# A change to a kernel

A Trainium2 kernel in Tile. Each change is traced through the code before it is run; then its result is given, and at the end why.

## The inputs

The reference program's inputs, by name, type and shape:

~~~text
x: float32 [8, 512, 1024]
ctx_2048: float32 [8, 512, 1024]
g_xattn: float32 [1]
g_ffn: float32 [1]
L0_xattn_Wi: float32 [3072, 16]
L0_xattn_bi: float32 [16]
L0_xattn_Wf: float32 [3072, 16]
L0_xattn_bf: float32 [16]
L0_xattn_ln_scale: float32 [1024]
L0_ffn_router_w: float32 [16, 1024]
L0_ffn_gate_w: float32 [16, 1024, 512]
L0_ffn_up_w: float32 [16, 1024, 512]
L0_ffn_down_w: float32 [16, 512, 1024]
L0_ffn_shared_gate_w: float32 [1024, 1024]
L0_ffn_shared_up_w: float32 [1024, 1024]
L0_ffn_shared_down_w: float32 [1024, 1024]
~~~

## The kernel

This version passes the check below. Parts that the changes do not touch are left out, as marked.

~~~python
from collections import deque
from contextlib import ExitStack
import concourse.bass as bass
import concourse.tile as tile
from concourse import mybir
from concourse._compat import with_exitstack
from concourse.masks import make_identity
F32 = mybir.dt.float32
I32 = mybir.dt.int32
U32 = mybir.dt.uint32
AF = mybir.ActivationFunctionType
ALU = mybir.AluOpType
AX = mybir.AxisListType
PSUM = bass.MemoryType.PSUM
DRAM = bass.MemoryType.DRAM
P = 128
S = 512
D = 1024
NH = 16
DH = 64
NE = 16
F = 512
NS = S // P
NC = D // P
NFC = F // P
LN_EPS = 1e-5
# ... lines 27 to 35 stand in the diff
FIRST = 4
@with_exitstack
def flamingo_layer(
    ctx: ExitStack,
    tc: tile.TileContext,
    x: bass.AP,
    ctx_in: bass.AP,
    g_xattn: bass.AP,
    g_ffn: bass.AP,
# ... lines 45 to 53 left out
    sh_gate_w: bass.AP,
    sh_up_w: bass.AP,
    sh_down_w: bass.AP,
    out: bass.AP,
):
    nc = tc.nc
    B = x.shape[0]
    T = B * S
    NT = T // P
# ... lines 63 to 69 stand in the diff
        ap = ap.unsqueeze(axis)
        shape = list(ap.shape)
        shape[axis] = n
        return ap.to_broadcast(shape)
    const = ctx.enter_context(tc.tile_pool(name="const", bufs=1))
    dram = ctx.enter_context(tc.tile_pool(name="dram", bufs=1, space=DRAM))
    ident = const.tile([P, P], F32, name="ident")
    make_identity(nc, ident)
    mhalf = const.tile([P, NH], F32, name="mhalf")
# ... lines 79 to 85 left out
    x1_d = [dram.tile([P, D], F32, name=f"x1_d{i}") for i in range(NT - 4 * HELD)]
    yT_d = [dram.tile([P, NC * P], F32, name=f"yT_d{i}") for i in range(NT)]
    y_d = dram.tile([T, D], F32, name="y_d")
# ... lines 89 to 91 left out
    wtop_d = dram.tile([2 * T, 1], F32, name="wtop_d")
    acc_d = dram.tile([T + P, D], F32, name="acc_d")
    def inverse_deviation(pool, mv, eps: float, shape, out_ap=None):
        ve = pool.tile(shape, F32, tag="ve", name="ve")
        nc.gpsimd.tensor_scalar(ve, mv, eps, None, ALU.add)
# ... lines 97 to 100 left out
    def row_stats(pool, row):
        st = pool.tile([P, 2, 6], F32, tag="bst", name="bst")
        for k in range(2):
            nc.vector.bn_stats(st[:, k, :], row[:, k * 512 : (k + 1) * 512])
# ... lines 105 to 107 left out
    ps = ctx.enter_context(tc.tile_pool(name="ps", bufs=2, space=PSUM))
    rs = ctx.enter_context(tc.tile_pool(name="rs", bufs=1))
    expert_of = rs.tile([P, 2, NT], F32, name="expert_of")
    slot_of = rs.tile([P, 2, NT], F32, name="slot_of")
    rank_of = rs.tile([P, 2, NT], F32, name="rank_of")
    count = rs.tile([P, NE], F32, name="count")
    nc.vector.memset(count, 0.0)
    cap = rs.tile([P, NE], F32, name="cap")
    order_i = rs.tile([1, NE], I32, name="order_i")
# ... lines 117 to 123 stand in the diff
        t = pool.tile([P, n], I32, tag="iota_i", name=name + "_i", bufs=1)
        nc.gpsimd.iota(t, pattern=[[step, n]], base=base, channel_multiplier=mult)
        o = pool.tile([P, n], F32, name=name)
        nc.gpsimd.tensor_copy(o, t)
        return o
    def one_hots(small, big, slot, col_p, col_j, rowid, i: int):
        slot_i, lo_i = (small.tile([P, 2], I32, tag=x, name=x) for x in ("slot_i", "lo_i"))
        lo, hi = (small.tile([P, 2], F32, tag=x, name=x) for x in ("lo", "hi"))
        nc.vector.tensor_copy(slot_i, slot)
        nc.vector.tensor_scalar(lo_i, slot_i, P - 1, None, ALU.bitwise_and)
        nc.vector.tensor_copy(lo, lo_i)
        nc.vector.tensor_tensor(hi, slot, lo, ALU.subtract)
        out = []
        for k in range(2):
            place = big.tile([P, P], F32, tag="place", name="place", bufs=2)
            nc.vector.tensor_scalar(place, col_p, lo[:, k : k + 1], None, ALU.is_equal)
            which = big.tile([P, col_j.shape[1]], F32, tag="which", name="which", bufs=2)
            row = rowid[:, k * NT + i : k * NT + i + 1]
            nc.vector.tensor_scalar(which, col_j, hi[:, k : k + 1], row, ALU.is_equal, ALU.mult)
            out.append((place, which))
        return out
    def rows_and_tokens(pool, found, rows, toks_, wrows):
        n = found.shape[1]
        spare = iota(pool, "spare", n, T, 0, 1)
        none, dest, second = (pool.tile([P, n], F32, name=x) for x in ("none", "dest", "second"))
        nc.vector.tensor_scalar(none, found, 0.0, None, ALU.is_equal)
        nc.vector.scalar_tensor_tensor(dest, found, -1.0, none, ALU.add, ALU.add)
        nc.vector.tensor_scalar(second, dest, float(T), -float(T), ALU.is_ge, ALU.mult)
# ... lines 152 to 156 left out
        nc.vector.tensor_copy(rows, second)
# ... lines 158 to 167 left out
    def fill(n: float = 1):
# ... lines 169 to 179 left out
    def shared_units(tiles, near=None):
        st: dict = {}
        n = len(tiles) * P
        def load_y():
# ... lines 184 to 187 left out
            for t, i in enumerate(tiles):
# ... lines 189 to 195 left out
        def chunk(k: int):
            if k == 0:
                st["hT"] = sh.tile([P, 2 * NFC, 2 * P], F32, tag="hT2", name="sh_hT")
            wg, wu = st.pop(k)
            pg = ps.tile([P, 2, 2 * P], F32, tag="g", name="pgu")
            for half, w in enumerate((wg, wu)):
# ... lines 202 to 208 left out
            nc.vector.tensor_mul(st["hT"][:, k, :n], act[:, :n], pg[:, 1, :n])
            return last.ins
        def load_row(t: int):
            st["row", t] = sh.tile([P, D], F32, tag="base", name="sh_base", bufs=2)
            nc.sync.dma_start(st["row", t], x1_d[tiles[t]])
        def project_down(t: int, half: int):
            cols = slice(half * 512, (half + 1) * 512)
            po = ps.tile([P, 512], F32, tag="o", name="pso")
            for k in range(2 * NFC):
                last = nc.tensor.matmul(
                    po, lhsT=st["hT"][:, k, t * P : (t + 1) * P], rhs=sh_down[:, k, cols],
                    start=(k == 0), stop=(k == 2 * NFC - 1),
                )
            row = st["row", t]
            nc.vector.scalar_tensor_tensor(row[:, cols], po, tgf, row[:, cols], ALU.mult, ALU.add)
            if half == 1:
                nc.sync.dma_start(acc_d[tiles[t] * P : (tiles[t] + 1) * P, :], row)
            return last.ins
        cost = len(tiles) / 2
        us = [Unit(lambda k=k: chunk(k), lambda k=k: load_chunk(k), cost) for k in range(2 * NFC)]
        for t in range(len(tiles)):
            us.append(Unit(lambda t=t: project_down(t, 0), lambda t=t: load_row(t)))
            us.append(Unit(lambda t=t: project_down(t, 1)))
# ... lines 232 to 236 left out
    sh = early.enter_context(tc.tile_pool(name="sh", bufs=1, side="right"))
    sh_down = sh.tile([P, 2 * NFC, D], F32, name="sh_down")
    streamed = ExitStack()
    sw = streamed.enter_context(tc.tile_pool(name="sw", bufs=2, side="right"))
    def stream(k: int):
        cols = slice(k * P, (k + 1) * P)
        wg = sw.tile([P, NC, P], F32, tag="swg", name="swg")
        nc.sync.dma_start(wg, sh_gate_w[:, cols].rearrange("(c p) f -> p c f", p=P))
        wu = sw.tile([P, NC, P], F32, tag="swu", name="swu")
        nc.sync.dma_start(wu, sh_up_w[:, cols].rearrange("(c p) f -> p c f", p=P))
        return wg, wu
    with ExitStack() as actx:
        ac = actx.enter_context(tc.tile_pool(name="ac", bufs=1))
        wk = actx.enter_context(tc.tile_pool(name="wk", bufs=2))
        sm = actx.enter_context(tc.tile_pool(name="sm", bufs=3))
        gt = actx.enter_context(tc.tile_pool(name="gt", bufs=2))
# ... lines 253 to 255 left out
        def load_x(i: int):
            q = toks[i] = Tok()
            b, c = i // NS, i % NS
            q.x = wk.tile([P, D], F32, tag="x", name="x_sb", bufs=3)
            nc.sync.dma_start(q.x, x[b, c * P : (c + 1) * P, :])
        def load_kv(i: int):
            q, b, c = toks[i], i // NS, i % NS
            q.kv = wk.tile([P, D], F32, tag="kv", name="kv")
# ... lines 264 to 266 left out
        w3 = wk.tile([P, 3 * NC, 32], F32, tag="sq", name="w3", bufs=1)
        nc.sync.dma_start(w3[:, :, 0:NH], wi.rearrange("(c p) h -> p c h", p=P))
        nc.scalar.dma_start(w3[:, :, NH:], wf.rearrange("(c p) h -> p c h", p=P))
        bias_i = ac.tile([NH, 1], F32, name="bias_i")
        bias_f = ac.tile([NH, 1], F32, name="bias_f")
        nc.scalar.dma_start(bias_i, bi.unsqueeze(1))
        nc.scalar.dma_start(bias_f, bf.unsqueeze(1))
        ones_p = ac.tile([P, P], F32, name="ones_p")
        nc.gpsimd.memset(ones_p, 1.0)
        ones = ones_p[:NH, :]
        before_p = ac.tile([P, P], F32, name="before_p")
        nc.gpsimd.affine_select(
            out=before_p, in_=ones_p, compare_op=ALU.is_gt, fill=0.0, base=0,
            pattern=[[1, P]], channel_multiplier=-1,
        )
        col_e = iota(ac, "col_e", NE, 0, 1, 0)
        col_p = iota(ac, "col_p", P, 0, 1, 0)
        col_j = iota(ac, "col_j", NT_, 0, P, 0)
# ... lines 285 to 290 stand in the diff
        nc.vector.memset(sums, 0.0)
        groups = ident.rearrange("p (g j) -> p j g", j=32)
        nc.vector.reduce_sum(sums[:, 0:NH], groups[:, 0:NH, :], AX.X)
        nc.vector.reduce_sum(sums[:, 32:48], groups[:, NH:, :], AX.X)
        vs = [ac.tile([P, NH, DH + 1], F32, name=f"v{k}") for k in range(2)]
        for v in vs:
            nc.gpsimd.memset(v[:, :, DH : DH + 1], 1.0)
        rows3 = [ac.tile([80, P], F32, name=f"rows{k}") for k in range(2)]
        for r in rows3:
            nc.gpsimd.memset(r, 0.0)
        state = ac.tile([P, NH // 2, 2 * (DH + 1)], F32, name="state")
        nc.gpsimd.memset(state, 0.0)
        zeros = state.rearrange("p c e -> p (c e)")
        nc.scalar.dma_start(acc_d[T : T + P, :], zeros[:, :D])
        zero80 = ac.tile([P, NT_], F32, name="zero80")
        nc.gpsimd.memset(zero80, 0.0)
        uptos = [ac.tile([P, 5, NE], F32, name=f"upto{k}") for k in range(2)]
        for upto in uptos:
            nc.gpsimd.memset(upto, 0.0)
        wgt = ac.tile([P, 2 * NC, 32], F32, name="wgt")
        rwT = ac.tile([P, NC, 32], F32, name="rwT")
# ... lines 312 to 314 left out
        def prep_router():
            nc.vector.tensor_scalar(lnsc, lnsc, tgx, None, ALU.mult)
            rw = wk.tile([NE, D], F32, tag="u", name="rw", bufs=1)
            nc.scalar.dma_start(rw, router_w)
            nc.vector.memset(rwT, 0.0)
            prw = ps.tile([P, NC, NE], F32, tag="tr", name="prw")
            for c in range(NC):
                nc.tensor.transpose(prw[:, c, :], rw[:, c * P : (c + 1) * P], ident[:NE, :NE])
            nc.scalar.copy(rwT[:, :, 0:NE], prw)
        def transposed(dst, src_of, copies):
            for half in range(2):
                pt = ps.tile([P, 4, P], F32, tag="tr", name="pt")
                for k in range(4):
                    nc.tensor.transpose(pt[:, k, :], src_of(half * 4 + k), ident)
                last = copies[half](dst[:, half * 4 : half * 4 + 4, :], pt)
            return last.ins
        def in_groups(w, moving, n):
            pp = ps.tile([P, P], F32, tag="tr", name="pp")
# ... lines 333 to 337 left out
            parts = gt.tile([P, P], F32, tag="parts", name="parts")
            nc.scalar.copy(parts, pp)
            return parts
        def normed(row, mean, rstd):
            o = wk.tile([P, D], F32, tag="row", name="row", bufs=2)
            normed.last = nc.vector.tensor_scalar(o, row, mean, rstd, ALU.subtract, ALU.mult).ins
# ... lines 344 to 349 left out
        def prep_values(i: int):
# ... lines 351 to 354 left out
            nc.vector.reduce_sum(mean, heads, AX.X)
            nc.vector.scalar_tensor_tensor(
                q.v[:, :, 0:DH], bcast(mean, 2, DH), -1.0 / DH, heads, ALU.mult, ALU.add
            )
        def prep_queries(i: int):
            q = toks[i]
            q.qT = wk.tile([P, NC, P], F32, tag="qT", name="qT")
            q.turned = transposed(q.qT, lambda c: q.xn[:, c * P : (c + 1) * P], [nc.scalar.copy] * 2)
        def prep_keys(i: int):
            q = toks[i]
            q.kT = wk.tile([P, NC, P], F32, tag="kT", name="kT")
            transposed(q.kT, lambda c: q.kv[:, c * P : (c + 1) * P], [nc.vector.tensor_copy] * 2)
        def gate_products(i: int):
            q = toks[i]
            q.parts = in_groups(wgt, lambda c: (q.qT if c < NC else q.kT)[:, c % NC, :], 2 * NC)
        def prep_gates(i: int, after=()):
            q, last, first = toks[i], i % NS == NS - 1, i % NS == 0
            pg = ps.tile([48, P], F32, tag="tr", name="pg")
            with ExitStack() as order:
                pinned(order, after)
                nc.tensor.matmul(pg, lhsT=sums, rhs=q.parts, start=True, stop=True)
            def row(name, bufs=2):
                return gt.tile([NH, P], F32, tag=name, name=name, bufs=bufs)
            f = row("f", 1)
            a, en, w = (rows3[i % 2][32 * k : 32 * k + NH, :] for k in range(3))
            nc.scalar.copy(f, pg[32:48, :])
            nc.vector.tensor_scalar(a, pg[0:NH, :], bias_i, None, ALU.add)
            nc.vector.tensor_scalar(f, f, bias_f, None, ALU.add)
            z, u, lnu, eq = (row(n, 1) for n in ("z", "u", "lnu", "eq"))
            nc.vector.scalar_tensor_tensor(z, f, -1.0, f, ALU.mult, ALU.min)
            nc.scalar.activation(z, z, AF.Exp)
            nc.vector.tensor_scalar(u, z, 1.0, None, ALU.add)
            nc.scalar.activation(lnu, u, AF.Ln)
            nc.vector.tensor_scalar(u, u, -1.0, None, ALU.add)
            nc.vector.tensor_scalar(eq, u, 0.0, None, ALU.is_equal)
# ... lines 390 to 395 left out
            nc.vector.scalar_tensor_tensor(f, f, 0.0, lnu, ALU.min, ALU.subtract)
            q.cum, q.m = row("cum"), row("m")
            before = None if first else toks[i - 1]
            nc.vector.tensor_tensor_scan(
                q.cum, ones, f, 0.0 if first else before.cum[:, P - 1 : P], ALU.mult, ALU.add
            )
            nc.vector.tensor_sub(a, a, q.cum)
            nc.vector.tensor_tensor_scan(
                q.m, a, a, LOWEST if first else before.m[:, P - 1 : P], ALU.max, ALU.max
            )
            nm = row("nm", 1)
            nc.vector.tensor_scalar(nm, q.m, -1.0, None, ALU.mult)
            q.d = wk.tile([P, NH, P], F32, tag="d", name="d")
# ... lines 409 to 413 left out
            if not first:
                e = row("e", 1)
                nc.scalar.activation(e, q.m, AF.Exp, bias=before.m[:, P - 1 : P], scale=-1.0)
                nc.sync.dma_start(e_d[i], e)
                q.eb = wk.tile([P, NC, P], F32, tag="eb", name="eb")
                for hh in range(2):
                    nc.sync.dma_start(
                        q.eb[hh * DH : (hh + 1) * DH, :, :],
# ... lines 422 to 428 left out
        def prep_columns(i: int):
            q, last, first = toks[i], i % NS == NS - 1, i % NS == 0
            pc = ps.tile([P, 5, NH], F32, tag="tr", name="pc")
            nc.tensor.transpose(pc.rearrange("p k h -> p (k h)"), rows3[i % 2], ident[:80, :80])
            q.cols = sm.tile([P, 3, NH], F32, tag="cols", name="cols", bufs=2)
            nc.vector.tensor_copy(q.cols, pc[:, 0:5:2, :])
            if i > 0:
                q.cut = nc.gpsimd.affine_select(
                    out=q.d, in_=q.d, compare_op=ALU.is_ge, fill=NEG, base=0,
                    pattern=[[0, NH], [1, P]], channel_multiplier=-1,
                ).ins
            if not first:
                q.decay = sm.tile([P, NC], F32, tag="decay", name="decay", bufs=2)
                nc.vector.tensor_copy(q.decay, q.eb[:, :, P - 1])
                nc.vector.scalar_tensor_tensor(
                    q.eb, q.eb, DH**-0.5, q.qT, ALU.mult, ALU.mult
                )
            if not last:
                q.wv = wk.tile([P, NH, DH + 1], F32, tag="wv", name="wv", bufs=1)
# ... lines 448 to 453 left out
        def prep_weights(i: int, g: int):
            q = toks[i]
            if i == 0:
                for half in range(2):
                    heads = slice(8 * g + 4 * half, 8 * g + 4 * half + 4)
                    pm = ps.tile([P, 4, P], F32, tag="g", name="pm")
                    for k, h in enumerate(range(NH)[heads]):
                        row = ident[:NH, h : h + 1].to_broadcast([NH, P])
# ... lines 462 to 464 left out
                    nc.gpsimd.affine_select(
                        out=q.d[:, heads, :], in_=q.d[:, heads, :], compare_op=ALU.is_ge, fill=0.0, base=0,
                        pattern=[[0, 4], [1, P]], channel_multiplier=-1,
# ... lines 468 to 474 left out
        def scores(i: int, g: int):
            q = toks[i]
            banks = [ps.tile([P, 4, P], F32, tag="a", name="psc") for _ in range(2)]
            for k in range(8):
                h = 8 * g + k
                lanes = slice((h % 2) * DH, (h % 2 + 1) * DH)
# ... lines 481 to 491 left out
        def values(i: int, g: int):
            q, first = toks[i], i % NS == 0
# ... lines 494 to 514 left out
        def grow(i: int):
            q, first = toks[i], i % NS == 0
            parts = [(slice(hh * DH, (hh + 1) * DH), slice(hh * (DH + 1), (hh + 1) * (DH + 1))) for hh in range(2)]
# ... lines 518 to 560 left out
        def finish_rows(i: int):
            q = toks[i]
            nc.sync.dma_start(x1_d[i] if i < NT - 4 * HELD else acc_d[i * P : (i + 1) * P, :], q.x)
# ... lines 564 to 567 left out
        def turn_rows(i: int):
            q = toks[i]
            yT = q.yT = wk.tile([P, NC, P], F32, tag="yT", name="yT", bufs=1)
# ... lines 571 to 579 left out
        def route_products(i: int):
            q = toks[i]
            q.parts = in_groups(rwT, lambda c: q.yT[:, c, :], NC)
        def finish_route(i: int, after=()):
            q = toks[i]
            pl = ps.tile([P, NE], F32, tag="o", name="pl")
            with ExitStack() as order:
                pinned(order, after)
                nc.tensor.matmul(pl, lhsT=q.parts, rhs=sums[:, 0:NE], start=True, stop=True)
            r = group_of(i)
            k = i - r.first
# ... lines 591 to 593 left out
            return i == r.first + r.n - 1
        class Group:
            def __init__(self, first: int, n: int):
                self.first, self.n = first, n
# ... lines 598 to 601 left out
        def group_of(i: int) -> Group:
            first, n = (i // 4 * 4, 4) if i < NT - 4 else (NT - 4, 2) if i < NT - 2 else (i, 1)
            if first not in groups:
                groups[first] = Group(first, n)
            return groups[first]
        def route_group(first: int):
            r = groups[first]
            n = r.n
            tiles = slice(first, first + n)
            nc.vector.tensor_copy(expert_of[:, :, tiles].rearrange("p k t -> p t k"), r.top_at[:, :n, 0:2])
            nc.vector.tensor_copy(ltop[:, :, tiles].rearrange("p k t -> p t k"), r.top[:, :n, 0:2])
            at = sm.tile([P, 2, n], F32, tag="at2", name="at2")
            nc.vector.tensor_copy(at, expert_of[:, :, tiles])
            hot = sm.tile([P, 2, n, NE], F32, tag="hot", name="hot", bufs=2)
            nc.vector.tensor_tensor(hot, bcast(bcast(col_e, 1, n), 1, 2), bcast(at, 3, NE), ALU.is_equal)
            both = sm.tile([P, n, NE], F32, tag="both", name="both", bufs=2)
            nc.vector.tensor_add(both, hot[:, 0], hot[:, 1])
            upto = uptos[first // 4 % 2]
            for k in range(n):
                nc.vector.tensor_add(upto[:, k + 1, :], upto[:, k, :], both[:, k, :])
            r.at, r.hot, r.both, r.upto = at, hot, both, upto
        def place_group(first: int, after=()):
            r = groups[first]
            n = r.n
            at, hot, both, upto = r.at, r.hot, r.both, r.upto
            tiles = slice(first, first + n)
            pn = ps.tile([P, n + 1, NE], F32, tag="o", name="pn")
            with ExitStack() as order:
                pinned(order, after)
                nc.tensor.matmul(pn[:, :n, :], lhsT=before_p, rhs=both, start=True, stop=False)
# ... lines 632 to 634 left out
            nc.vector.tensor_tensor(pos, bcast(count, 1, n), pn[:, :n, :], ALU.add)
            nc.vector.tensor_tensor(count, count, pn[:, n, :], ALU.add)
            nc.vector.tensor_tensor(hot, hot, bcast(pos, 1, 2), ALU.mult)
            rank = sm.tile([P, 2, n], F32, tag="rank", name="rank")
            nc.vector.reduce_sum(rank, hot, AX.X)
            nc.vector.tensor_copy(rank_of[:, :, tiles], rank)
            slot, far = (sm.tile([P, 2, n], F32, tag=x, name=x) for x in ("slot", "far"))
            nc.vector.tensor_scalar(far, at, float(P - MAIN), float(NE * MAIN - MAIN), ALU.mult, ALU.add)
            nc.vector.scalar_tensor_tensor(far, rank, float(MAIN), far, ALU.is_ge, ALU.mult)
            nc.vector.scalar_tensor_tensor(slot, at, float(MAIN), rank, ALU.mult, ALU.add)
            nc.vector.tensor_add(slot, slot, far)
            nc.vector.tensor_scalar(far, rank, float(MAIN + REST), float(FAR), ALU.is_ge, ALU.mult)
            nc.vector.tensor_add(slot, slot, far)
            if n < 4:
                for k in range(n):
                    toks[first + k].slots = one_hots(sm, gt, slot[:, :, k], col_p, col_j, rowid, first + k)
                return
            slot_i = sm.tile([P, 2, n], I32, tag="slots_i", name="slots_i")
            nc.vector.tensor_copy(slot_i, slot)
            for k in range(n):
                for a in range(2):
                    nc.gpsimd.indirect_dma_start(
                        out=table_d[2 * k + a][:],
                        out_offset=bass.IndirectOffsetOnAxis(ap=slot_i[:, a, k : k + 1], axis=0),
                        in_=rowid[:, a * NT + first + k : a * NT + first + k + 1], in_offset=None,
                        bounds_check=NT_ * P - 1, oob_is_err=False,
                    )
        def route_slots(i: int):
            pk = ps.tile([P, NT_], F32, tag="o", name="pk")
            for k, (place, which) in enumerate(toks[i].slots):
                nc.tensor.matmul(pk, lhsT=place, rhs=which, start=(k == 0), stop=(k == 1))
            nc.vector.tensor_tensor(table, table, pk, ALU.add)
        def gather_table():
            rows = wk.tile([NT_, 8, P], F32, tag="row", name="trows", bufs=2)
            pk = ps.tile([P, NT_], F32, tag="o", name="pt8")
            for k in range(8):
                nc.sync.dma_start(rows[:, k, :], table_d[k].rearrange("(j p) o -> j (p o)", p=P))
                nc.tensor.matmul(pk, lhsT=rows[:, k, :], rhs=ident[:NT_, :NT_], start=(k == 0), stop=(k == 7))
            nc.vector.tensor_copy(table, pk)
# ... lines 674 to 710 left out
        route_products(0)
        finish_route(0)
        fill()
        prep_norm(2)
        each = (6 * (NT - 4 * HELD) - 1 - 3 * FIRST - RESERVE) / (4 * (NT - 1 - FIRST))
        waiting: deque[int] = deque()
        group = None
        for i in range(1, NT):
            nxt, last, back = i + 1 < NT, i % NS == NS - 1, i > 1
# ... lines 720 to 725 stand in the diff
            if nxt:
                prep_keys(i + 1)
            if back:
                head_norm(i - 1)
            fill(share)
            if group is not None:
                place_group(group, behind)
                if groups[group].n < 4:
                    waiting.extend(range(group, group + groups[group].n))
# ... lines 735 to 760 left out
            if back:
                whole = finish_route(i - 1, valued)
# ... lines 763 to 770 left out
            if back and whole:
                group = group_of(i - 1).first
# ... lines 773 to 779 left out
        waiting.append(NT - 2)
        while waiting:
            route_slots(waiting.popleft())
        turn_rows(NT - 1)
        route_products(NT - 1)
        finish_route(NT - 1)
        route_group(NT - 1)
        fill()
        place_group(NT - 1, behind)
        key, at = (ac.tile([P, NE], F32, name=x) for x in ("key", "at"))
        perm = wk.tile([P, NE, NE], F32, tag="qT", name="perm")
# ... lines 791 to 818 stand in the diff
            mixed, bcast(table[:, 0 : NE * NM].rearrange("p (e k) -> p k e", k=NM), 1, NE),
# ... lines 820 to 837 stand in the diff
        norm = ac.tile([P, NT], F32, name="norm")
        nc.vector.tensor_add(norm, less[:, 0, :], less[:, 1, :])
        nc.vector.reciprocal(norm, norm)
        nc.vector.tensor_scalar(norm, norm, tgf, None, ALU.mult)
        nc.vector.tensor_tensor(less, less, bcast(norm, 1, 2), ALU.mult)
        pw = ps.tile([2 * NT, P], F32, tag="tr", name="pw")
        nc.tensor.transpose(pw, less.rearrange("p k i -> p (k i)"), ident)
        wtop = ac.tile([2 * NT, P], F32, name="wtop")
        nc.vector.tensor_copy(wtop, pw)
        nc.sync.dma_start(wtop_d.rearrange("(r p) o -> r (p o)", p=P), wtop)
    wts = ctx.enter_context(tc.tile_pool(name="wts", bufs=4))
    gt_ = ctx.enter_context(tc.tile_pool(name="gat", bufs=5))
    def gathered(pool, index):
        t = pool.tile([P, D], F32, tag="gat", name="gat")
# ... lines 852 to 861 left out
    def scattered(index, row, rows=acc_d[:]):
        nc.gpsimd.indirect_dma_start(
            out=rows, out_offset=bass.IndirectOffsetOnAxis(ap=index, axis=0),
            in_=row, in_offset=None, compute_op=ALU.add,
        )
    def overflow(ov, ov2):
        col_e = iota(ov, "oe", NE, 0, 1, 0)
        col_p = iota(ov, "op", P, 0, 1, 0)
        col_j = iota(ov, "oj", NOV, 0, P, 0)
        rowid = iota(ov, "orow", 2 * NT, 1, P, 1)
        past = ov.tile([P, NE], F32, name="opast")
        nc.vector.tensor_sub(past, count, cap)
        full = ov.tile([P, NE, NOV], F32, name="ofull")
        nc.vector.tensor_tensor(full, bcast(past, 2, NOV), bcast(col_j, 1, NE), ALU.is_gt)
        tiles = ov.tile([P, NE], F32, name="otiles")
        nc.vector.reduce_sum(tiles, full, AX.X)
# ... lines 878 to 880 left out
        nc.vector.tensor_tensor_scan(end, ones, tiles, 0.0, ALU.mult, ALU.add)
        start = ov.tile([P, NE], F32, name="ostart")
        nc.vector.tensor_sub(start, end, tiles)
        n_i = ov.tile([1, 1], I32, name="on_i")
        nc.vector.tensor_copy(n_i, end[0:1, NE - 1 : NE])
        done = ov.tile([1, NOV, NE], F32, name="odone")
        at_j = ov.tile([1, NOV], F32, name="oat_j")
        nc.vector.tensor_scalar(at_j, col_j[0:1, :], 1.0 / P, None, ALU.mult)
        nc.vector.tensor_tensor(done, bcast(end[0:1, :], 1, NOV), bcast(at_j, 2, NE), ALU.is_le)
        nc.vector.reduce_sum(at_j, done, AX.X)
        nc.vector.tensor_scalar(at_j, at_j, float(NE - 1), None, ALU.min)
        exp_i = ov.tile([1, NOV], I32, name="oexp_i")
        nc.vector.tensor_copy(exp_i, at_j)
        nc.vector.scalar_tensor_tensor(start, start, float(P), cap, ALU.mult, ALU.subtract)
        found = ov.tile([P, NOV], F32, name="ofound")
        nc.vector.memset(found, 0.0)
        for i in range(NT):
            hot = ov2.tile([P, 2, NE], F32, tag="ohot", name="ohot")
            nc.vector.tensor_tensor(hot, bcast(col_e, 1, 2), bcast(expert_of[:, :, i], 2, NE), ALU.is_equal)
            caps = ov2.tile([P, 2, NE], F32, tag="ocaps", name="ocaps")
            nc.vector.tensor_tensor(caps, hot, bcast(cap, 1, 2), ALU.mult)
            near = ov2.tile([P, 2], F32, tag="onear", name="onear")
            nc.vector.reduce_sum(near, caps, AX.X)
            nc.vector.tensor_tensor(hot, hot, bcast(start, 1, 2), ALU.mult)
            slot = ov2.tile([P, 2], F32, tag="oslot", name="oslot")
            nc.vector.reduce_sum(slot, hot, AX.X)
            nc.vector.tensor_add(slot, slot, rank_of[:, :, i])
            nc.vector.tensor_tensor(near, rank_of[:, :, i], near, ALU.is_lt)
            nc.vector.scalar_tensor_tensor(slot, near, float(FAR), slot, ALU.mult, ALU.add)
            pk = ps.tile([P, NOV], F32, tag="tr", name="opk")
            for k, (place, which) in enumerate(one_hots(ov2, ov2, slot, col_p, col_j, rowid, i)):
                nc.tensor.matmul(pk, lhsT=place, rhs=which, start=(k == 0), stop=(k == 1))
            nc.vector.tensor_tensor(found, found, pk, ALU.add)
        rows, toks_, wrows = (ov.tile([P, NOV], I32, name=x) for x in ("orows", "otoks", "owrows"))
        rows_and_tokens(ov, found, rows, toks_, wrows)
        tok_d, row_d, wrow_d = (dram.tile([NOV, P], I32, name=x) for x in ("tok_d", "row_d", "wrow_d"))
        exp_d = dram.tile([NOV, 1], I32, name="exp_d")
        nc.sync.dma_start(tok_d.rearrange("t p -> p t"), toks_)
        nc.sync.dma_start(row_d.rearrange("t p -> p t"), rows)
        nc.sync.dma_start(wrow_d.rearrange("t p -> p t"), wrows)
        nc.sync.dma_start(exp_d.rearrange("t o -> o t"), exp_i)
        n = nc.values_load(n_i, min_val=0, max_val=NOV)
        with tc.For_i(0, n, 1) as i:
            one = bass.ds(i, 1)
            tok, to, wto = (ov.tile([P, 1], I32, name=x) for x in ("otok", "oto", "owto"))
# ... lines 926 to 929 left out
            ex = ov.tile([1, 1], I32, name="oex")
            nc.sync.dma_start(ex, exp_d[one])
            e = bass.ds(nc.sync.value_load(ex, min_val=0, max_val=NE - 1), 1)
            row = gathered(ov, tok)
            xT = ov.tile([P, NC, P], F32, name="oxT")
            for half in range(2):
                pt = ps.tile([P, 4, P], F32, tag="tr", name="optx")
                for c in range(4):
                    nc.tensor.transpose(pt[:, c, :], row[:, (half * 4 + c) * P : (half * 4 + c + 1) * P], ident)
                nc.scalar.copy(xT[:, half * 4 : half * 4 + 4, :], pt)
            hT = ov.tile([P, NFC, P], F32, name="ohT")
            for k in range(NFC):
                fs = slice(k * P, (k + 1) * P)
# ... lines 943 to 945 left out
                pgu = [ps.tile([P, P], F32, tag=tag, name="opgu") for tag in "ga"]
                for w, po in zip((wg, wu), pgu):
# ... lines 948 to 951 left out
                nc.vector.tensor_mul(hT[:, k, :], act, pgu[1])
            yo = ov.tile([P, D], F32, name="oyo")
            for half in range(2):
                cols = slice(half * 512, (half + 1) * 512)
                wd = ov.tile([P, NFC, 512], F32, name="owd")
                nc.sync.dma_start(wd, down_w[e][:, :, cols].rearrange("o (c p) d -> p (o c) d", p=P))
                po = ps.tile([P, 512], F32, tag="o", name="opo")
                for c in range(NFC):
                    nc.tensor.matmul(po, lhsT=hT[:, c, :], rhs=wd[:, c, :], start=(c == 0), stop=(c == NFC - 1))
                nc.vector.tensor_scalar(yo[:, cols], po, weight, None, ALU.mult)
            scattered(to, yo)
    JOBS = NE + 2 * HELD
    NQ = NC // 2
    NFQ = NFC // 2
    WIDE = MAIN + REST
# ... lines 967 to 982 stand in the diff
    def of_expert(e: int):
        return bass.ds(nc.sync.value_load(order_i[0:1, e : e + 1], min_val=0, max_val=NE - 1), 1)
    def load_hidden(n: int):
        e = n // 2
        if e >= JOBS:
            return
        if e < NE:
            w = (gate_w, up_w)[n % 2][of_expert(e)].rearrange("o (c p) f -> p (o c) f", p=P)
        else:
            fs = slice((e - NE) % 2 * F, ((e - NE) % 2 + 1) * F)
# ... lines 993 to 995 left out
    def load_down(e: int):
        if e >= JOBS:
            return
        wdn[e] = wts.tile([P, NFC, D], F32, tag="w", name="wd")
# ... lines 1000 to 1003 left out
        nc.sync.dma_start(wdn[e], w)
    load_hidden(0)
    load_hidden(1)
    load_down(0)
    load_hidden(2)
    def columns(e: int):
        if e not in xTs:
            xTs[e] = mx_.tile([P, NC, WIDE], F32, tag="xT", name="xT")
        return xTs[e]
    def transpose_rows(e: int, k: int):
        if (e, k) not in gat:
# ... lines 1015 to 1021 stand in the diff
            pt = ps.tile([P, 4, P], F32, tag="tr", name="ptx")
            for c in range(4):
                nc.tensor.transpose(pt[:, c, :], row[:, (half * 4 + c) * P : (half * 4 + c + 1) * P], ident)
            for n, (dst, cols) in enumerate(parts):
                copy = nc.scalar.copy if (half + n) % 2 == 0 else nc.vector.tensor_copy
                copy(dst[:, half * 4 : half * 4 + 4, :], pt[:, :, cols])
        gather(e + 1 + rest, k)
    def load_rows(q: int):
        x = columns(NE + 2 * q)
        for t in range(NM):
            nc.sync.dma_start(
                x[:, :, t * P : (t + 1) * P], yT_d[held_tile(q, t)].rearrange("p (c t) -> p c t", t=P)
            )
    def held_tile(q: int, t: int) -> int:
        return NT - NM * (HELD - q) + t
    def token_sums(e: int):
        if e >= JOBS:
            return
# ... lines 1040 to 1046 stand in the diff
        t1, t2, t4 = (sums[:, k, :, :h] for k in range(3))
        nc.vector.tensor_tensor(t1, b12, b11, ALU.subtract)
        nc.vector.tensor_tensor(t2, b22, t1, ALU.subtract)
        nc.vector.tensor_tensor(b12, b22, b12, ALU.subtract)
        nc.vector.tensor_tensor(t4, b21, t2, ALU.subtract)
        xTs[e, "b"] = [b11, b21, b22, t4, t1, t2, b12]
    sums: dict = {}
    def weight_sums(g: int):
        n, i = g // 2, g % 2
# ... lines 1056 to 1063 left out
        nc.gpsimd.tensor_tensor(s1, a21, a22, ALU.add)
        nc.gpsimd.tensor_tensor(s2, s1, a11, ALU.subtract)
        nc.gpsimd.tensor_tensor(a21, a11, a21, ALU.subtract)
        nc.gpsimd.tensor_tensor(s4, a12, s2, ALU.subtract)
# ... lines 1068 to 1073 left out
    for k in range(NM + 1):
        transpose_rows(0, k)
    early.close()
    nov = nc.values_load(nov_i, min_val=0, max_val=2 * T)
    with tc.If(nov > 0):
        with tc.tile_pool(name="ov", bufs=1, side="right") as ov, tc.tile_pool(name="ov2", bufs=2, side="right") as ov2:
            overflow(ov, ov2)
    mv_ = ctx.enter_context(tc.tile_pool(name="moe", bufs=1))
# ... lines 1082 to 1084 left out
    def bank():
        nonlocal turn
        turn += 1
        return ps.tile([P, 512], F32, tag="gao"[turn % 3], name="pq")
    def product(n: int, left, right):
        out = bank()[:, :n]
        chunks = left.shape[1]
        for c in range(chunks):
            nc.tensor.matmul(out, lhsT=left[:, c, :], rhs=right[:, c, :], start=(c == 0), stop=(c == chunks - 1))
        return out
    def kept(name, n: int):
        return hd.tile([P, 512], F32, tag=name, name=name)[:, :n]
# ... lines 1097 to 1103 stand in the diff
            out = xTs[self.e, "h"][:, 2 * f + self.i, t * self.h : (t + 1) * self.h]
            if self.up:
                up = hd.tile([P, WIDE // 2], F32, tag="up", name="up")[:, : self.h]
                nc.vector.tensor_tensor(up, part, other, ALU.add)
                nc.vector.tensor_tensor(out, out, up, ALU.mult)
            else:
                nc.vector.tensor_tensor(out, part, other, ALU.add)
                nc.scalar.activation(out, out, AF.Silu)
        def begin(self):
            if self.up == 0 and self.i == 0:
                xTs[self.e, "h"] = mv_.tile([P, NFC, WIDE], F32, tag="hT", name="hT")
            u = self.u = kept("u", self.h)
            nc.scalar.copy(u, self.product(1))
            self.quarter(0, 0, self.product(2), u)
            nc.vector.tensor_tensor(u, self.product(6), u, ALU.add)
            self.u3 = kept("u3", self.h)
            nc.vector.tensor_tensor(self.u3, self.product(7), u, ALU.add)
        def finish(self):
            p5 = self.product(5)
            self.quarter(1, 1, p5, self.u3)
            nc.vector.tensor_tensor(self.u, p5, self.u, ALU.add)
            self.quarter(0, 1, self.product(3), self.u)
            self.quarter(1, 0, self.product(4), self.u3)
            sums.pop(self.g)
    def down_sums(e: int, k: int):
        w = wdn[e]
        b11, b12, b21, b22 = (w[:, q * NFQ : (q + 1) * NFQ, cols] for q in range(2) for cols in halves)
        if k == 0:
            t = hd.tile([P, 4, NFQ, 512], F32, tag="t", name="dsum", bufs=1)
            wdn[e, "b"] = [b11, b21, b22] + [t[:, n] for n in range(4)]
        t4, t1, t2, t3 = wdn[e, "b"][3:]
        out, p, q = ((t1, b12, b11), (t2, b22, t1), (t3, b22, b12), (t4, b21, t2))[k]
        nc.gpsimd.tensor_tensor(out, p, q, ALU.subtract)
    def down_tiles(e: int, i: int):
        a11, a12, a21, a22 = (
            xTs[e, "h"][:, q * NFQ : (q + 1) * NFQ, (i + 2 * t) * P : (i + 2 * t + 1) * P]
# ... lines 1140 to 1143 left out
        nc.vector.tensor_tensor(s1, a21, a22, ALU.add)
        nc.vector.tensor_tensor(s2, s1, a11, ALU.subtract)
        nc.vector.tensor_tensor(a21, a11, a21, ALU.subtract)
        nc.vector.tensor_tensor(s4, a12, s2, ALU.subtract)
        lefts = [a11, a12, s4, a22, s1, s2, a21]
        rows = [mv_.tile([P, D], F32, tag="yo", name="yo", bufs=3) for _ in range(2)]
        def times(k: int):
            return product(512, lefts[k - 1], wdn[e, "b"][k - 1])
        def quarter(t: int, half: int, part, other):
            nc.vector.tensor_tensor(rows[t][:, halves[half]], part, other, ALU.add)
# ... lines 1154 to 1157 left out
        nc.vector.tensor_tensor(u, times(6), u, ALU.add)
        nc.vector.tensor_tensor(u3, times(7), u, ALU.add)
        quarter(1, 0, p4, u3)
        p5 = times(5)
        quarter(1, 1, p5, u3)
        nc.vector.tensor_tensor(u, p5, u, ALU.add)
        quarter(0, 1, times(3), u)
        for t in (1, 0):
            if e >= NE:
                add_shared(e, i + 2 * t, rows[t])
                continue
            j = e * NM + i + 2 * t
# ... lines 1170 to 1185 stand in the diff
        nc.sync.dma_start(xTs[q, "sum"], acc_d[first : first + NM * P, :].rearrange("(t p) d -> p t d", p=P))
    def add_shared(e: int, t: int, part):
        q, half = (e - NE) // 2, (e - NE) % 2
        row = xTs[q, "sum"][:, t, :]
        nc.vector.scalar_tensor_tensor(row, part, tgf, row, ALU.mult, ALU.add)
        if half == 1:
            i = held_tile(q, t)
            nc.sync.dma_start(out_rows[i * P : (i + 1) * P, :], row)
    done = 0
    def copy_done(n: int):
        nonlocal done
        n = min(n, NT - NM * HELD - done)
        if n > 0:
            rows = slice(done * P, (done + n) * P)
            nc.sync.dma_start(out_rows[rows, :], acc_d[rows, :])
        done += n
    for e in range(JOBS):
# ... lines 1203 to 1223 left out
        if e % 2 == 1:
            transpose_rows(e + 1, NM)
# ... lines 1226 to 1228 left out
        if has_rest(e):
            down_rest(e)
        load_hidden(2 * e + 4)
    assert done == NT - NM * HELD
# ... lines 1233 to 1238 left out
def kernel(**inputs):
# ... lines 1240 to 1246 left out
    for name in _INS:
        a = _np.ascontiguousarray(inputs[name])
        arrays[f"in_{name}_dram"] = a
        args.append(
            nc.dram_tensor(f"in_{name}_dram", a.shape, _mybir.dt.from_np(a.dtype), kind="ExternalInput").ap()
        )
    shape = inputs["x"].shape
    args.append(nc.dram_tensor("out_0_dram", shape, _mybir.dt.float32, kind="ExternalOutput").ap())
# ... lines 1255 to 1258 left out
~~~

## The check

Each version is built for the chip and then run in the instruction-level simulator with its race detector on. The run must end, and the outputs must be finite and agree with the reference within bounds. A version can fail by a data race, a semaphore race, a deadlock, NaN or inf, wrong values, a read of memory that it has not written, or a refusal by the build. The simulator fills memory that was never written with NaN and refuses most reads of bytes that still belong to an earlier tile. Tile gives a tile its slot at its first write; tiles of one tag take their slots in the order in which the code first writes them, while other ready work may be reordered; a deadlock over slots is found when the kernel is built.

## Change 1, to the kernel above

~~~diff
--- before.py
+++ after.py
@@ -27,9 +27,12 @@
 HEAD_EPS = 1e-6
 NEG = -1e30
 LOWEST = -3e38
+WIDTHS = (576, 576, 560, 552, 544, 536, 528, 524, 520, 512, 512, 512, 504, 500, 496, 488)
 MAIN = 512
 REST = 64
 PAIRS = 5
+HALVED = 4
+QUARTER = 32
 HELD = 3
 SINGLE = 2
 RESERVE = 8
@@ -63,7 +66,7 @@
     NM = MAIN // P
     NT_ = NE * NM + NE
     NJ = NE * NM + 3 * PAIRS
-    NOV = (2 * T - 2 * MAIN) // P + 2
+    NOV = (2 * T - 2 * min(WIDTHS)) // P + 2
     FAR = 2**17
     out_rows = out.rearrange("b s d -> (b s) d")
     def bcast(ap: bass.AP, axis: int, n: int) -> bass.AP:
@@ -117,7 +120,7 @@
     table = rs.tile([P, NT_], F32, name="table")
     tok_i = rs.tile([P, NJ], I32, name="tok_i")
     row_i = rs.tile([P, NJ], I32, name="row_i")
-    half_i = rs.tile([P, 2 * PAIRS], I32, name="half_i")
+    part_i = rs.tile([P, 2 * PAIRS], I32, name="part_i")
     wrow_i = rs.tile([P, NJ], I32, name="wrow_i")
     nov_i = rs.tile([1, 1], I32, name="nov_i")
     def iota(pool, name, n, base, step, mult):
@@ -285,6 +288,26 @@
         tie = iota(ac, "tie", NE, NE - 1, -1, 0)
         rowid = iota(ac, "rowid", 2 * NT, 1, P, 1)
         ltop = ac.tile([P, 2, NT], F32, name="ltop")
+        widths = ac.tile([P, NE], F32, name="widths")
+        valid = ac.tile([P, NJ], F32, name="valid")
+        part_of = ac.tile([P, 2], F32, name="part_of")
+        def prep_widths():
+            lane = ac.tile([P, 3], F32, name="lane")
+            low = ac.tile([P, 3], I32, name="low")
+            nc.gpsimd.iota(low, pattern=[[0, 3]], base=0, channel_multiplier=1)
+            for k, n in ((1, P // 2), (2, P // 4)):
+                nc.vector.tensor_scalar(low[:, k : k + 1], low[:, k : k + 1], n - 1, None, ALU.bitwise_and)
+            nc.vector.tensor_copy(lane, low)
+            for k, n in ((1, P // 2), (2, P // 4)):
+                part = part_of[:, k - 1 : k]
+                nc.vector.tensor_tensor(part, lane[:, 0:1], lane[:, k : k + 1], ALU.subtract)
+                nc.vector.tensor_scalar(part, part, 1.0 / n, None, ALU.mult)
+            nc.gpsimd.memset(valid, 1.0)
+            for e, n in enumerate(WIDTHS):
+                nc.gpsimd.memset(widths[:, e : e + 1], float(n))
+                for j, k, m in ((e * NM + NM - 1, 0, n - MAIN + P), (NE * NM + PAIRS + e, 1 if e < HALVED else 2, n - MAIN)):
+                    if j < NJ and m < P:
+                        nc.vector.tensor_scalar(valid[:, j : j + 1], lane[:, k : k + 1], float(max(m, 0)), None, ALU.is_lt)
         lnsc = ac.tile([P, D], F32, name="lnsc")
         nc.scalar.dma_start(lnsc, ln_scale.unsqueeze(0).to_broadcast([P, D]))
         sums = ac.tile([P, 48], F32, name="sums")
@@ -720,6 +743,8 @@
             share = 0.75 if i <= FIRST else each
             if nxt:
                 prep_queries(i + 1)
+            if i == FIRST:
+                prep_widths()
             prep_weights(i, 0)
             prep_weights(i, 1)
             scores(i, 0)
@@ -791,28 +816,33 @@
         nc.vector.scalar_tensor_tensor(key, count, float(NE), tie, ALU.mult, ALU.add)
         nc.vector.tensor_tensor(perm, bcast(key, 1, NE), bcast(key, 2, NE), ALU.is_gt)
         nc.vector.reduce_sum(at, perm, AX.X)
-        nc.vector.tensor_scalar(cap, at, float(2 * PAIRS), float(REST), ALU.is_lt, ALU.mult)
-        nc.vector.tensor_scalar(cap, cap, float(MAIN), None, ALU.add)
+        nc.vector.tensor_tensor(perm, bcast(at, 1, NE), bcast(col_e, 2, NE), ALU.is_equal)
+        width = wk.tile([P, NE, NE], F32, tag="qT", name="width")
+        nc.vector.tensor_tensor(width, perm.rearrange("p n e -> p e n"), bcast(widths, 1, NE), ALU.mult)
+        nc.vector.reduce_sum(cap, width, AX.X)
         past = ac.tile([P, NE], F32, name="past")
         nc.vector.tensor_sub(past, count, cap)
         nc.vector.tensor_scalar(past, past, 0.0, None, ALU.max)
         far = ac.tile([P, 1], F32, name="far")
         nc.vector.reduce_sum(far, past, AX.X)
         nc.vector.tensor_copy(nov_i, far[0:1, :])
-        nc.vector.tensor_tensor(perm, bcast(at, 1, NE), bcast(col_e, 2, NE), ALU.is_equal)
-        named = wk.tile([1, NE, NE], F32, tag="qT", name="named")
+        named = wk.tile([1, NE, NE], F32, tag="eb", name="named")
         nc.vector.tensor_tensor(named, perm[0:1], bcast(col_e[0:1, :], 1, NE), ALU.mult)
         order = ac.tile([1, NE], F32, name="order")
         nc.vector.reduce_sum(order, named, AX.X)
         nc.vector.tensor_copy(order_i, order)
         fill()
         route_slots(NT - 1)
-        both = wk.tile([REST, 2, REST], F32, tag="kT", name="both_halves")
-        nc.vector.tensor_copy(both, bcast(ident[:REST, :REST], 1, 2))
-        pr = ps.tile([P, NE], F32, tag="tr", name="pr")
-        nc.tensor.matmul(
-            pr, lhsT=both.rearrange("k a p -> k (a p)"), rhs=table[:REST, NE * NM :], start=True, stop=True
-        )
+        sides_t = wk.tile([REST, 2, P], F32, tag="kT", name="sides_t")
+        for k, n in ((0, REST), (1, QUARTER)):
+            nc.vector.tensor_copy(
+                sides_t[:, k, :].rearrange("p (a q) -> p a q", q=n), bcast(ident[:REST, :n], 1, P // n)
+            )
+        pr = ps.tile([P, 2, NE], F32, tag="tr", name="pr")
+        for k in range(2):
+            nc.tensor.matmul(
+                pr[:, k, :], lhsT=sides_t[:, k, :], rhs=table[:REST, NE * NM :], start=True, stop=True
+            )
         ordered = wk.tile([P, NJ], F32, tag="kT", name="ordered")
         mixed = wk.tile([P, NE, NM, NE], F32, tag="row", name="mixed", bufs=2)
         nc.vector.tensor_tensor(
@@ -820,18 +850,25 @@
             bcast(perm, 2, NM), ALU.mult,
         )
         nc.vector.reduce_sum(ordered[:, 0 : NE * NM].rearrange("p (e k) -> p e k", k=NM), mixed, AX.X)
-        nc.vector.tensor_tensor(perm, perm, bcast(pr, 1, NE), ALU.mult)
-        rest = ac.tile([P, NE], F32, name="rest")
-        nc.vector.reduce_sum(rest, perm, AX.X)
-        nc.vector.tensor_copy(ordered[:, NE * NM + PAIRS :], rest[:, : 2 * PAIRS])
-        rest = rest.rearrange("p (q a) -> p q a", a=2)
-        which_half = ac.tile([P, 1], F32, name="which_half")
+        rest = ac.tile([P, 2, NE], F32, name="rest")
+        for k in range(2):
+            mixed = wk.tile([P, NE, NE], F32, tag="row", name="mixed_rest", bufs=2)
+            nc.vector.tensor_tensor(mixed, perm, bcast(pr[:, k, :], 1, NE), ALU.mult)
+            nc.vector.reduce_sum(rest[:, k, :], mixed, AX.X)
+        parts = ordered[:, NE * NM + PAIRS :]
+        nc.vector.tensor_copy(parts[:, :HALVED], rest[:, 0, :HALVED])
+        nc.vector.tensor_copy(parts[:, HALVED:], rest[:, 1, HALVED : 2 * PAIRS])
+        pairs = rest[:, 0, :].rearrange("p (q a) -> p q a", a=2)
         for a in range(2):
             lanes = slice(a * REST, (a + 1) * REST)
-            nc.vector.tensor_copy(ordered[lanes, NE * NM : NE * NM + PAIRS], rest[lanes, 0:PAIRS, a])
-            nc.vector.memset(which_half[lanes], float(a))
+            nc.vector.tensor_copy(ordered[lanes, NE * NM : NE * NM + PAIRS], pairs[lanes, 0:PAIRS, a])
+        nc.vector.tensor_mul(ordered, ordered, valid)
         rows_and_tokens(ac, ordered, row_i, tok_i, wrow_i)
-        nc.vector.tensor_scalar(half_i, row_i[:, NE * NM + PAIRS :], 2.0, which_half, ALU.mult, ALU.add)
+        for k, those in enumerate((slice(0, HALVED), slice(HALVED, 2 * PAIRS))):
+            rows = row_i[:, NE * NM + PAIRS :][:, those]
+            nc.vector.tensor_scalar(
+                part_i[:, those], rows, float((2, 4)[k]), part_of[:, k : k + 1], ALU.mult, ALU.add
+            )
         less = wk.tile([P, 2, NT], F32, tag="qT", name="less")
         nc.vector.tensor_tensor(less, ltop, bcast(ltop[:, 0, :], 1, 2), ALU.subtract)
         nc.scalar.activation(less, less, AF.Exp)
@@ -967,16 +1004,19 @@
     sides = (slice(0, REST), slice(REST, P))
     halves = (slice(0, D // 2), slice(D // 2, D))
     half_rows = acc_d[:].rearrange("r (h d) -> (r h) d", h=2)
+    quarter_rows = acc_d[:].rearrange("r (q d) -> (r q) d", q=4)
     mx_ = ctx.enter_context(tc.tile_pool(name="mx", bufs=2))
     gat, wslot, xTs, ws, wdn = {}, {}, {}, {}, {}
+    def width_of(e: int) -> int:
+        return WIDTHS[e] if e < NE else MAIN
     def has_rest(e: int) -> bool:
-        return e < 2 * PAIRS
+        return width_of(e) > MAIN
     def gather(e: int, k: int):
         if e < NE and (k < NM or has_rest(e)):
             j = e * NM + k if k < NM else NE * NM + e // 2
             gat[e, k] = gathered(gt_, tok_i[:, j : j + 1])
             first = NE * NM + PAIRS + e
-            for j in (j,) if k < NM else (first, first + 1):
+            for j in (j,) if k < NM else [first + a for a in range(2) if has_rest(e + a)]:
                 wslot[j] = weight_of(gt_, wrow_i[:, j : j + 1], 12)
     for k in range(NM + 1):
         gather(0, k)
@@ -1015,7 +1055,11 @@
             return
         row, rest = gat.pop((e, k)), k == NM
         if rest:
-            parts = [(columns(e + a)[:, :, MAIN:], sides[a]) for a in range(2)]
+            parts = []
+            for a in range(2):
+                if has_rest(e + a):
+                    n = width_of(e + a) - MAIN
+                    parts.append((columns(e + a)[:, :, MAIN : MAIN + n], slice(a * REST, a * REST + n)))
         else:
             parts = [(columns(e)[:, :, k * P : (k + 1) * P], slice(0, P))]
         for half in range(2):
@@ -1040,7 +1084,7 @@
         if e > NE and (e - NE) % 2 == 1:
             xTs[e, "b"] = xTs[e - 1, "b"]
             return
-        h = MAIN // 2 + (REST // 2 if has_rest(e) else 0)
+        h = width_of(e) // 2
         x = columns(e)
         b11, b12, b21, b22 = (x[:, q * NQ : (q + 1) * NQ, t * h : (t + 1) * h] for q in range(2) for t in range(2))
         sums = tk.tile([P, 3, NQ, WIDE // 2], F32, tag="t", name="tsum")
@@ -1097,7 +1141,7 @@
     class Step:
         def __init__(self, e: int, s: int):
             self.e, self.up, self.i, self.g = e, s // 2, s % 2, 4 * e + s
-            self.h = MAIN // 2 + (REST // 2 if has_rest(e) else 0)
+            self.h = width_of(e) // 2
         def product(self, k: int):
             return product(self.h, sums[self.g][k - 1], xTs[self.e, "b"][k - 1])
         def quarter(self, f: int, t: int, part, other):
@@ -1170,16 +1214,18 @@
             nc.scalar.activation(rows[t], rows[t], AF.Copy, scale=wslot.pop(j))
             scattered(row_i[:, j : j + 1], rows[t])
     def down_rest(e: int):
-        out = bank()
+        n = 2 if e < HALVED else 4
+        lanes, size = P // n, D // n
+        out = bank()[:, :size]
         for c in range(NFC):
-            for r, cols in zip(sides, halves):
+            for k in range(n):
                 nc.tensor.matmul(
-                    out[r, :], lhsT=xTs[e, "h"][:, c, MAIN:], rhs=wdn[e][:, c, cols],
-                    start=(c == 0), stop=(c == NFC - 1),
+                    out[k * lanes : (k + 1) * lanes, :], lhsT=xTs[e, "h"][:, c, MAIN : MAIN + lanes],
+                    rhs=wdn[e][:, c, k * size : (k + 1) * size], start=(c == 0), stop=(c == NFC - 1),
                 )
-        yo = mv_.tile([P, D], F32, tag="yo", name="yo", bufs=3)[:, :512]
+        yo = mv_.tile([P, D], F32, tag="yo", name="yo", bufs=3)[:, :size]
         nc.scalar.activation(yo, out, AF.Copy, scale=wslot.pop(NE * NM + PAIRS + e))
-        scattered(half_i[:, e : e + 1], yo, half_rows)
+        scattered(part_i[:, e : e + 1], yo, half_rows if n == 2 else quarter_rows)
     def held_sums(q: int):
         xTs[q, "sum"] = mx_.tile([P, NM, D], F32, tag="xT", name="held")
         first = held_tile(q, 0) * P
~~~

### Trace

1. The hunks, in order.
- Adds `WIDTHS`, `HALVED = 4`, `QUARTER = 32`.
- `NOV` uses `min(WIDTHS)` = 488.
- `half_i` becomes `part_i`, same shape.
- New `ac` tiles `widths`, `valid`, `part_of`, `lane`, `low`; `prep_widths` fills them.
- `prep_widths()` is called at `i == FIRST`.
- `cap` comes from `width` (tag `qT`); `named` moves to tag `eb`; `sides_t` (tag `kT`); `pr` grows to `[P, 2, NE]` (tag `tr`).
- `rest` doubles; `mixed_rest` (tag `row`); `ordered` is masked by `valid`; `part_i` is written in two parts.
- `quarter_rows`, `width_of`; `has_rest` and `wslot` loads follow the widths.
- `transpose_rows` copies only `n` rest columns.
- `h = width_of(e) // 2` in `token_sums` and `Step`.
- `down_rest` splits into 2 or 4 lane groups.

2. Constants. `NM` = 4, `NJ` = 64 + 15 = 79. `WIDTHS[e] - MAIN` for e = 0..8 is 64, 64, 48, 40, 32, 24, 16, 12, 8; for e = 9..11 it is 0; for 12..15 it is -8, -12, -16, -24. `has_rest` now holds for e = 0..8, where it held for 0..9.

3. `prep_widths`. `low` holds p, p & 63, p & 31; the integer `bitwise_and` with `n - 1` has the form of `lo_i` in `one_hots`. `part_of[:, 0]` = p // 64 and `part_of[:, 1]` = p // 32. For the last main column, m = n - 384: e = 12 gives 120 < 128, so lanes 120..127 are masked. For rest columns j = 69 + e < 79, so e ≤ 9, and e = 9 gives m = 0, fully masked. The readers of `widths` and `valid` come after the loop over i, so the writes precede them.

4. Slots. Does `width` starve tag `qT` (bufs 2)? `perm` holds one slot, `width` the other until `reduce_sum(cap, width)`; `less` then takes that one. `named` on `eb` no longer competes. On `kT`, `sides_t` and `ordered` fill two slots. On `row`, `mixed` is released after its reduce, and the two `mixed_rest` rotate. No cycle forms.

5. `pr`. Two matmuls with `start=True, stop=True` write columns 0..15 and 16..31 of one bank, 128 bytes in all. The Trainium skill, "PSUM — Partial Sum Buffer", states that a first matmul clears written-bits and not data, so k = 0's result survives. `mixed_rest` has one PSUM input. `perm` is still the one-hot, since the in-place multiply is gone.

6. `part_i`. Columns 0..3 get `row * 2 + p // 64`, columns 4..9 get `row * 4 + p // 32`; all ten are written. `sides_t[:, 1]` repeats the first 32 rest slots four times, and e = 4 needs 32 at most. The pair columns 64..68 stay unmasked, so they gather real tokens whose extra columns are simply not copied.

7. `gather`. Whether `gather(e, NM)` runs for odd e depends on the callers: `gather(0, k)` and `gather(e + 1 + rest, k)` give e = 0, 2, 4, 6, 8. At e = 8, `wslot[77]` is loaded and `wslot[78]` is skipped; `down_rest(9)` no longer runs, so each pop has its load.

8. Who writes `xT`? In `transpose_rows(e, NM)`, expert 2 gets columns 512..559, expert 3 gets 512..551, expert 8 gets 512..519. `token_sums` reads `t * h : (t + 1) * h`, that is 0..2h - 1: 0..559 for e = 2 (h = 280), 0..519 for e = 8 (h = 260), 0..487 for e = 15. Every read lies inside what the copies wrote.

9. Who writes `hT`? `begin` allocates a new tile for each e, `mv_.tile([P, NFC, WIDE], F32, tag="hT", name="hT")`, 576 columns. The only printed first writer is `quarter`: `out = xTs[self.e, "h"][:, 2 * f + self.i, t * self.h : (t + 1) * self.h]`. With t in 0, 1 it covers columns 0..2h - 1, which is 0..`WIDTHS[e]` - 1. In the passing code 2h was 576 or 512, equal to everything that was read.

10. Does `down_rest` stay inside that range? It reads `xTs[e, "h"][:, c, MAIN : MAIN + lanes]`.
- e = 0, 1: n = 2, lanes = 64, reads 512..575, written to 575. Covered.
- e = 2: lanes = 64, reads 512..575, written to 559. Columns 560..575 are unwritten.
- e = 3: written to 551, so 24 columns are unwritten.
- e = 4: n = 4, lanes = 32, reads 512..543, written to 543. Covered.
- e = 8: reads 512..543, written to 519.

11. Does `down_tiles` stay inside it? It reads `(i + 2 * t) * P : (i + 2 * t + 1) * P`, reaching column 511. For e = 12, 2h = 504, so columns 504..511 are unwritten; for e = 15, 488..511. The diff adds no memset of `hT`, and no printed line of `begin` clears it. The `valid` mask redirects the resulting rows to spare destinations but does not remove the reads.

12. What do those bytes hold at e = 2? Pool `moe` has `bufs=1`, so the tile for e = 2 takes the slot that e = 0 and e = 1 filled to column 575. Columns 560..575 of chunk c = 0 still belong to the earlier tile. They are finite, which is why the arithmetic alone would survive, but the simulator refuses a matmul's read of bytes that still belong to an earlier tile. The first matmul of `down_rest(2)`, c = 0, k = 0, makes that read as `lhsT`, on every schedule. Lines 1203 to 1223 of the job loop are left out; the diff does not alter them.

13. Is there a build refusal before the run? For n = 4, outputs start at partitions 0, 32, 64, 96 with 32 weight columns and 256 moving columns. The Trainium skill, "TensorE: Matmul & The Clock Gate", allows column tiles at those four starts. Each k has its own quadrant, so `start=(c == 0)` clears only its own group's bits. That page also carries a note about a hardware bug in quadrant 3 in its bus table, so a refusal at partition 96 stays a smaller possibility that the printed lines do not decide.

14. Space. `ac` grows by 64 + 316 + 8 + 12 + 12 + 64 bytes before padding. `NOV` goes from (2T - 1024) // 128 + 2 to (2T - 976) // 128 + 2, the same value for T a multiple of 512, as both floors give 2T/128 - 8. The totals cannot be formed from the printed lines.

15. Duplicate scatter rows. Masked lanes get `found` = 0 and, by `spare = iota(pool, "spare", n, T, 0, 1)`, row T + p; times 4 plus p // 32 stays unique and below 4(T + P). Part of `rows_and_tokens` is left out.

16. Forecast. The routing, slots and PSUM groups close. The stale read of `hT` columns 560..575 in `down_rest(2)` is certain and comes first in the run, ahead of the same fault at e = 3, 5..8 and in `down_tiles` for e = 12..15. A refusal of the partition-96 matmul or a space limit would come earlier but is only possible. The expected failure is a read of another tile's bytes.

Verdict before the run: it reads memory that it has not written, or goes out of bounds (chance of passing: 7 in 100).

### Result

The version read memory that it had not written, or went out of bounds.

~~~text
RuntimeError: Attempt to read data for sbuf tensor hT_14581 (id: 2234) accessed memory that's potentially conflicting with
  - hT_14099 (line 1158, id: 2184)
~~~

## Trying a fix

Steps 10 and 12 found this: `hT_14581` is the new tile and `hT_14099` the earlier one whose bytes it still shows. Step 11's reads share the slip. The fix writes the tail, because narrower reads alone would leave PSUM rows unwritten under the full-height copy.

~~~diff
--- before.py
+++ after.py
@@ -1156,5 +1156,8 @@
         def begin(self):
             if self.up == 0 and self.i == 0:
-                xTs[self.e, "h"] = mv_.tile([P, NFC, WIDE], F32, tag="hT", name="hT")
+                hT = xTs[self.e, "h"] = mv_.tile([P, NFC, WIDE], F32, tag="hT", name="hT")
+                tail = (REST if self.e < HALVED else QUARTER) if has_rest(self.e) else 0
+                if 2 * self.h < MAIN + tail:
+                    nc.vector.memset(hT[:, :, 2 * self.h : MAIN + tail], 0.0)
             u = self.u = kept("u", self.h)
             nc.scalar.copy(u, self.product(1))
~~~

The memset covers 560..575 for e = 2, 552..575 for e = 3, up to 543 for e = 5..8, and up to 511 for e = 12..15, so every printed read of `hT` is written. It adds no tile and no space. It becomes the first write of `hT`, waiting for the earlier tile's reads and writes. Zero rows go to spare destinations. A fault later in the run, such as a semaphore race or wrong values, could still show. Chance of passing: 77 in 100.

The patched version passed the check.

The run confirms that the build and the simulator accept the tail memset; the patched version was not run on a chip. It cures the fault: the bytes are really written, and nothing of the change is given up. Step 11's columns are filled by the same line, but no run tested them alone. "Zero rows go to spare destinations" rests partly on left-out lines of `rows_and_tokens`, so it is likely, not settled. Exact zeros hold only for `down_rest`: in `down_tiles` the sum `s2` joins the tail columns with real ones, so there the spare rows are zero only up to rounding. The printed code shows no further place to mend.

## Why change 1 failed

A fresh tile in a reused slot owns only what has been written since it was taken; a matmul operand or vector input read from it, as here, must stay inside that range. `begin` takes such a tile for each job. Before the change 2h was 576 or 512, exactly what `down_rest` and `down_tiles` read, so equal widths alone protected these lines.

On a chip (not run) the stale columns hold finite values of earlier jobs. In `down_rest` each `lhsT` column feeds only its own output partition, and `valid` zeroes those lanes in `ordered`, which likely sends them to `spare` rows. In `down_tiles` the sum `s2` joins the same columns of both `t` tiles, so for e = 12..15 stale values also enter products for real rows, where they likely cancel up to rounding. Part of `rows_and_tokens` and of `down_tiles` is left out, so the absence of harm is likely and not settled.

The trace in hindsight. Steps 9, 10 and 12 decided it, and hold. Step 14's sum for `ac` is 4 bytes too large, since the diff also removes `which_half`; nothing rested on it. The order of reads in steps 12 and 16 rested on the left-out job loop, and step 15 on left-out lines of `rows_and_tokens`. The message names the two tiles but neither the job nor the reader, so that the refused read was the one in `down_rest(2)` is inferred.

The patched version's pass settles the doubts of steps 13 and 14: the build accepted the output at partition 96 and the space. The second fault, step 11's reads for e = 12..15, is absent from the patched version, where `tail` = 0 makes the memset run from `2 * self.h` to column 511.

To carry over. When a change narrows the columns that are written into a freshly allocated tile, list every reader's column range for each loop value and compare it with the new written range. Masking the results afterwards leaves the read of the earlier tile's bytes in place.
